# A change to a kernel

A Trainium2 kernel in raw Bass. Each change is traced through the code before it is run; then its result is given, and at the end why.

## The inputs

From the reference program:

~~~python
kernel_name = 'mk_seq_preln_d1_jaxref_r8_dc0886'
_drawn_inputs = setup_inputs
def setup_inputs(seed: int=0):
    np.random.seed(seed)
    _w = jnp.asarray
    def _L0_attn_setup():
        import jax, jax.numpy as jnp
        import numpy as np
        B, L, D = (2, 256, 128)
        H, HD = (16, 64)
        LD = 32
        key = jax.random.key(seed)
        ks = jax.random.split(key, 6)
        s = lambda fan_in: 1.0 / np.sqrt(fan_in)
        x_bld = jax.random.normal(ks[0], (B, L, D), dtype=jnp.float32)
        Wq = jax.random.normal(ks[1], (D, H, HD), dtype=jnp.float32) * s(D)
        Wkv_down = jax.random.normal(ks[2], (D, LD), dtype=jnp.float32) * s(D)
        Wk_up = jax.random.normal(ks[3], (LD, H, HD), dtype=jnp.float32) * s(LD)
        Wv_up = jax.random.normal(ks[4], (LD, H, HD), dtype=jnp.float32) * s(LD)
        Wout = jax.random.normal(ks[5], (H, HD, D), dtype=jnp.float32) * s(H * HD)
        return {'x_bld': x_bld, 'Wq': Wq, 'Wkv_down': Wkv_down, 'Wk_up': Wk_up, 'Wv_up': Wv_up, 'Wout': Wout}
    _L0_attn_in = _L0_attn_setup()
    def _L0_ffn_setup():
        import jax, jax.numpy as jnp
        import numpy as np
        TEMPERATURE = 0.5
        CAPACITY_FACTOR = 1.25
        TOP_K = 1
        key = jax.random.key(seed)
        ks = jax.random.split(key, 5)
        B, S, D, H, E = (4, 256, 128, 256, 8)
        s = 0.02
        return {'x': jax.random.normal(ks[0], (B, S, D), jnp.float32), 'gate_w': jax.random.normal(ks[1], (E, D), jnp.float32) * s, 'gate_b': jnp.zeros((E,), jnp.float32), 'rms_w': jnp.ones((E,), jnp.float32), 'w1': jax.random.normal(ks[2], (E, D, H), jnp.float32) * s, 'b1': jnp.zeros((E, H), jnp.float32), 'w2': jax.random.normal(ks[3], (E, H, D), jnp.float32) * s, 'b2': jnp.zeros((E, D), jnp.float32)}
    _L0_ffn_in = _L0_ffn_setup()
    _d = {'L0_attn_x_bld': _L0_attn_in['x_bld'], 'L0_attn_Wq': _L0_attn_in['Wq'], 'L0_attn_Wkv_down': _L0_attn_in['Wkv_down'], 'L0_attn_Wk_up': _L0_attn_in['Wk_up'], 'L0_attn_Wv_up': _L0_attn_in['Wv_up'], 'L0_attn_Wout': _L0_attn_in['Wout'], 'L0_ffn_gate_w': _L0_ffn_in['gate_w'], 'L0_ffn_gate_b': _L0_ffn_in['gate_b'], 'L0_ffn_rms_w': _L0_ffn_in['rms_w'], 'L0_ffn_w1': _L0_ffn_in['w1'], 'L0_ffn_b1': _L0_ffn_in['b1'], 'L0_ffn_w2': _L0_ffn_in['w2'], 'L0_ffn_b2': _L0_ffn_in['b2']}
    _x0 = _d['L0_attn_x_bld']
    _d['L0_attn_x_bld'] = jax.random.normal(jax.random.fold_in(jax.random.key(seed), 1), (32, 256, 128), dtype=_x0.dtype)
    del _x0
    return _d
def setup_inputs(seed=0):
    import zlib
    import numpy as np
    out = dict(_drawn_inputs(seed))
    spreads = {'L0_ffn_gate_b': (0.0, 0.1),
     'L0_ffn_rms_w': (1.0, 0.2),
     'L0_ffn_b1': (0.0, 0.1),
     'L0_ffn_b2': (0.0, 0.1)}
    factors = {}
    for name, (base, spread) in spreads.items():
        noise = np.random.default_rng([zlib.crc32(name.encode()), seed]).standard_normal(out[name].shape)
        drawn = base * np.exp(spread * noise) if base else spread * noise
        out[name] = jnp.asarray(drawn.astype(out[name].dtype))
    for name, factor in factors.items():
        out[name] = (out[name] * factor).astype(out[name].dtype)
    return out
~~~

## The kernel

This version passes the check below. Parts that the changes do not touch are left out, as marked.

~~~python
import concourse.bass as bass
from concourse import mybir
from contextlib import ExitStack
def preln_block(nc, x, Wq, Wkv, Wk_up, Wv_up, Wout, gate_w, gate_b, rms_w, w1, b1, w2, b2, out):
    F32, F32R, BF16 = mybir.dt.float32, mybir.dt.float32r, mybir.dt.bfloat16
    ALU, ACT, AX = mybir.AluOpType, mybir.ActivationFunctionType, mybir.AxisListType
    B, L, D = x.shape
    _, H, HD = Wq.shape
    C = Wkv.shape[1]
    E, _, FH = w1.shape
    P = 128
    G = P // C
    NG = H // G
    QT = L // P
    NT = B * QT
    NBUF = 3
    PR = 6
    HC = E * FH // P
# ... lines 19 to 21 left out
    SQ = NT // 4
    FIRST = SQ // 4
# ... lines 24 to 28 left out
    x_tiles = x.rearrange("b (s p) d -> p (b s) d", p=P)
    out_tiles = out.rearrange("b (s p) d -> p (b s) d", p=P)
    keep = ExitStack()
    with keep:
        def sem(name):
            return keep.enter_context(nc.semaphore(name))
        def sb(name, shape, dt=F32):
            return keep.enter_context(nc.sbuf_tensor(name, shape, dt))
        X = sb("X", [P, NT, D])
# ... lines 38 to 41 left out
        ident = sb("ident", [P, P])
        w1_raw = sb("w1_raw", [P, E, FH])
        w2_raw = sb("w2_raw", [P, HC, D])
        banks = [keep.enter_context(nc.psum_tensor(f"bank{i}", [P, 512], F32)) for i in range(2)]
        SA = keep.enter_context(nc.psum_tensor("scores_q", [P, 3, 512], F32))
        SB_ = keep.enter_context(nc.psum_tensor("scores_k", [P, 3, 512], F32))
        Qs = [sb(f"Qstack{i}", [P, H, L], F32R) for i in range(NBUF)]
        Ls = [sb(f"Lstack{i}", [P, L], F32R) for i in range(NBUF)]
        Ln = [sb(f"latent{i}", [P, QT, C], F32) for i in range(NBUF)]
        Pr = [sb(f"probs{i}", [P, PG + G * P], F32) for i in range(PR)]
        xn = sb("xn", [P, QT, D], F32)
# ... lines 53 to 55 left out
        q_hi = sb("q_hi", [P, NG, L], F32R)
        q_lo = sb("q_lo", [P, NG, L], F32R)
        qmax = sb("qmax", [P, H, QT], F32)
        m_hi = sb("m_hi", [H * QT, P], F32R)
        m_lo = sb("m_lo", [H * QT, P], F32R)
        O = sb("O", [P, NG, L], F32)
        On = sb("On", [P, NG, L], F32)
        rden = sb("rden", [P, P], F32)
        rdb = sb("rdb", [P, NG, L], F32)
        wq_sb = Pr[0][:, 0:H * HD]
        wk_sb = Pr[1][0:C, 0:H * HD]
        wv_sb = Pr[2][0:C, 0:H * HD]
        wo_sb = Pr[3][:, 0:H * HD].rearrange("p (g o) -> p g o", o=D)
        wqT = Pr[4][:, 0:H * HD].rearrange("p (g d) -> p g d", d=D)
        wkT = Pr[5][:, 0:H * C].rearrange("p (g s c) -> p g s c", s=2, c=C)
        wvT = Pr[5][:, H * C:H * C + H // 2 * C].rearrange("p (g c) -> p g c", c=C)
        wlat = sb("wlat", [P, C], F32)
        wlat_hi, wlat_lo = sb("wlat_hi", [P, 3, C], F32R), sb("wlat_lo", [P, 3, C], F32R)
        A_hi, A_lo = sb("A_hi", [P, H, C], F32R), sb("A_lo", [P, H, C], F32R)
        A_full = O[:, 0:H * C // L, :].rearrange("p t q -> p (t q)")
        Wvo = sb("Wvo", [P, NG, D], F32)
# ... lines 77 to 87 stand in the diff
        stats_done, aggr_done = sem("stats_done"), sem("aggr_done")
        xn_ready, xT_ready, xT_copied, xT_lo_done = sem("xn_ready"), sem("xT_ready"), sem("xT_copied"), sem("xT_lo_done")
        wlat_hi_done, wlat_done, A_lo_done = sem("wlat_hi_done"), sem("wlat_done"), sem("A_lo_done")
        lat_ready, lat_hi_done, lat_lo_done = sem("lat_ready"), sem("lat_hi_done"), sem("lat_lo_done")
        q_ready, q_hi_done, q_lo_done = sem("q_ready"), sem("q_hi_done"), sem("q_lo_done")
        rdb_in = sem("rdb_in")
        q_stacked = [[sem(f"q_stacked{i}_{t}") for t in range(NG)] for i in range(NBUF)]
        m_stacked = [sem(f"m_stacked{i}") for i in range(NBUF)]
        scores_ready, max_done = sem("scores_ready"), sem("max_done")
        mT_ready, mhi_done, m_done = sem("mT_ready"), sem("mhi_done"), sem("m_done")
        scoresT_ready, exp_done, masked, summed = sem("scoresT_ready"), sem("exp_done"), sem("masked"), sem("summed")
        o_ready, o_copied, d_ready, rden_done = sem("o_ready"), sem("o_copied"), sem("d_ready"), sem("rden_done")
        on_done, out_ready, x1_done, stats2_done = sem("on_done"), sem("out_ready"), sem("x1_done"), sem("stats2_done")
        def batches(eng, step):
            for i in range(B):
# ... lines 103 to 108 stand in the diff
            return SA if isinstance(b, int) and b == B - 1 and t % 2 else SB_
        def later(b, k):
            return not isinstance(b, int) or b >= k
        def turn(r, u, k):
            return r + (u + k) // NBUF, (u + k) % NBUF
        NH, RU, LAG = 4, 4, 2
        assert (B - 3) % NBUF == 2 and CH == 2 * L and D * 2 == L and E * 2 == H
        w1_hi, w1_lo = [Qs[i][:, 0:E, :] for i in (2, 0)]
        w2_hi, w2_lo = [Qs[i][:, E:2 * E, :].rearrange("p a (b d) -> p (a b) d", b=2) for i in (2, 0)]
        x_hi = [columns(q_hi, u) for u in range(2)]
        x_lo = [columns(q_lo, u) for u in range(2)]
        h_hi = [columns(Qs[1], k) for k in range(NH)]
        h_lo = [columns(Qs[1], NH + k) for k in range(NH)]
        hid = [Pr[2][:, CH * k:CH * k + CH] for k in range(NH)]
        y = [Pr[3][:, CH * u:CH * u + CH].rearrange("p (j d) -> p j d", d=D) for u in range(2)]
        b1_rows = sb("b1_rows", [HC, P], F32)
        b1_col = sb("b1_col", [P, HC], F32)
        gw = sb("gw", [E, D], F32)
        gw_parts = sb("gw_parts", [P, 2, E], F32R)
        gate_rows = sb("gate_rows", [1, 2, E], F32)
        b2_rows = sb("b2_rows", [E, D], F32)
# ... lines 130 to 132 left out
        b2_col = sb("b2_col", [D, 1], F32)
# ... lines 134 to 151 left out
        up_banks = [SB_[:, 2, :], SA[:, 0, :], SA[:, 1, :], SA[:, 2, :]]
        sum_banks = [banks[1], banks[0]]
        b1_in, gw_in, b2_in = sem("b1_in"), sem("gw_in"), sem("b2_in")
        small_ready, gwh_done, small_done, w_hi_done, w_lo_done = [sem(n_) for n_ in
            ("small_ready", "gwh_done", "small_done", "w_hi_done", "w_lo_done")]
        st2 = sb("st2", [P, CT, 6], F32)
        st2_done, aggrs_begun = sem("st2_done"), sem("aggrs_begun")
        fv = sem("fv")
        var_done, rstd2_done, xn2_done, xT2_ready, xhi_done, xlo_done = [sem(n_) for n_ in
            ("var_done", "rstd2_done", "xn2_done", "xT2_ready", "xhi_done", "xlo_done")]
        lg_ready, ms_done, rms_done, z_done, ez_done, norm_done = [sem(n_) for n_ in
            ("lg_ready", "ms_done", "rms_done", "z_done", "ez_done", "norm_done")]
        up_ready, hhi_done, hid_done, hlo_done, down_done = [sem(n_) for n_ in
            ("up_ready", "hhi_done", "hid_done", "hlo_done", "down_done")]
        gate_step, bias_added, yT_done, yT_turned, y_done = [sem(n_) for n_ in ("gate_step", "bias_added", "yT_done", "yT_turned", "y_done")]
        stored = [sem(f"stored{u}") for u in range(2)]
# ... lines 168 to 173 left out
            for c in range(NC - 2, NC):
                step(c, c // 2, c % 2, c + 1 < NC)
        def after(c, k):
            return not isinstance(c, int) or c >= k
# ... lines 178 to 200 stand in the diff
                                         src[t * C:(t + 1) * C, :, :].bitcast(F32)).then_inc(q_stacked[u][t], 16)
                def spread_sums(b):
                    sp.wait_ge(rden_done, b + 1)
                    for t in range(NG):
# ... lines 205 to 215 stand in the diff
                spread_sums(B - 1)
                def chunk_step(c, r, u, more):
                    sp.wait_ge(y_done, c + 1)
                    sp.dma_start(out_tiles[:, bass.ds(c * CT, CT), :], y[u][:, :, :]).then_inc(stored[u], 16)
                chunks(sp, chunk_step)
                for u in range(2):
                    sp.wait_ge(stored[u], 16 * (NC // 2))
            @block.gpsimd
            def _(pool):
                pool.memset(ident[:, :], 0.0).then_inc(zeroed, 1)
# ... lines 226 to 232 left out
                pool.affine_select(out=ident[:, :], in_=ident[:, :], compare_op=ALU.not_equal, fill=1.0, base=0,
                                   pattern=[[-1, P]], channel_multiplier=1).then_inc(consts, 1)
                def root(first, n, ready):
                    pool.wait_ge(var_ready, ready)
# ... lines 237 to 242 stand in the diff
                                   in_=one_t[:, :, :].rearrange("p t (w n) -> p t w n", n=2 * NG),
                                   compare_op=ALU.not_equal, fill=1.0, base=0,
                                   pattern=[[-1, 2 * NG], [0, C // (2 * NG)], [1, 2 * NG]], channel_multiplier=0).then_inc(consts, 1)
                def low_xT(b):
# ... lines 247 to 255 stand in the diff
                    blocks = Pr[(NG * u + t) % PR][:, :].rearrange("p (n q) -> p n q", q=P)
                    for part in (blocks[:, 0:2 * G:2, :], blocks[:, 2 * G:3 * G, :]):
                        ins = pool.affine_select(out=part, in_=part, compare_op=ALU.is_ge, fill=0.0, base=0,
                                                 pattern=[[0, G], [1, P]], channel_multiplier=-1)
                    ins.then_inc(masked, 1)
                def sum_probs(b, t, u):
                    blocks = Pr[(NG * u + t) % PR][:, :].rearrange("p (n q) -> p n q", q=P)
                    pool.wait_ge(masked, NG * b + t + 1)
                    pool.tensor_tensor(blocks[:, 3 * G:4 * G, :], blocks[:, 1:2 * G:2, :], blocks[:, 2 * G:3 * G, :],
                                       ALU.add).then_inc(summed, 1)
                def divide(b):
                    pool.wait_ge(o_copied, NG * b + NG)
                    pool.wait_ge(rdb_in, 16 * QT * NG * (b + 1))
                    if later(b, 1):
                        pool.wait_ge(out_ready, b)
                    pool.tensor_tensor(On[:, :, :], O[:, :, :], rdb[:, :, :], ALU.mult).then_inc(on_done, 1)
# ... lines 272 to 280 left out
                def step(i, r, u, ahead):
# ... lines 282 to 287 left out
                    mask_probs(i, 1, u)
                    if later(i, 1):
                        divide(i - 1)
                    mask_probs(i, 2, u)
# ... lines 292 to 299 stand in the diff
                def chunk_step(c, r, u, more):
                    if more:
                        rsqrt_var(c + 1, 1 - u)
                        gates(c + 1)
                chunks(pool, chunk_step)
# ... lines 305 to 323 stand in the diff
                        ins = act.activation(Wvo[:, s::2, :], SB_[:, s, 0:NG // 2 * D].rearrange("p (t o) -> p t o", o=D), ACT.Copy)
                    ins.then_inc(vo_copied, 1)
                def copy_xT(b):
                    act.wait_ge(xT_ready, b + 1)
                    act.activation(xT_hi[:, :], banks[0][:, 0:L], ACT.Copy)
                    act.activation(xnT[:, :], banks[0][:, 0:L], ACT.Copy).then_inc(xT_copied, 1)
                def high_latents(b, u):
                    act.wait_ge(lat_ready, b + 1)
                    act.activation(Ls[u][0:KS, :], banks[0][0:KS, 0:L], ACT.Copy)
                    act.activation(Ln[u][:, :, :].rearrange("p s c -> p (s c)"), banks[0][:, L:L + QT * C],
                                   ACT.Copy).then_inc(lat_hi_done, 1)
                def high_queries(b, before):
                    if before is not None:
                        for t in range(NG):
# ... lines 338 to 344 stand in the diff
                        act.dma_start(Qs[u][KS + k:KS + k + 1, :, :].rearrange("o h (s q) -> o (h s) q", q=P).bitcast(F32),
                                     src[:, :].bitcast(F32)).then_inc(m_stacked[u], 16)
                def copy_o(b, t):
                    act.wait_ge(o_ready, NG * b + t + 1)
                    if later(b, 1):
                        act.wait_ge(on_done, b)
                    act.activation(O[:, t, :], banks[int(t != 1)][:, 0:L], ACT.Copy).then_inc(o_copied, 1)
                def exps(b, t, u):
                    act.wait_ge(scoresT_ready, NG * b + t + 1)
                    if t >= 2 and later(b, 1):
                        act.wait_ge(d_ready, b)
                    if t < 2 and later(b, 2):
                        act.wait_ge(d_ready, b - 1)
# ... lines 358 to 370 stand in the diff
                stack_m(0, 0, 0)
                def step(i, r, u, ahead):
                    if ahead >= 2:
# ... lines 374 to 380 stand in the diff
                    if ahead >= 2:
                        high_latents(i + 2, (u + 2) % NBUF)
                    exps(i, 1, u)
                    if ahead == 1:
                        act.activation(w2_hi, w2_raw[:, :, :], ACT.Copy).then_inc(w_hi_done, 1)
                        act.wait_ge(small_done, 1)
                    if ahead >= 2:
                        high_queries(i + 2, turn(r, u, 1))
# ... lines 389 to 410 left out
                chunks(act, chunk_step)
            @block.vector
            def _(dve):
                dve.memset(wkT, 0.0).then_inc(k_zeroed, 1)
# ... lines 415 to 422 stand in the diff
                    dve.wait_ge(stats_done, piece + 1)
                    for k in range(first, first + n):
                        ins = dve.bn_aggr(mv[:, k, :], stats[:, k, :])
                    ins.then_inc(aggr_done, 1)
                    dve.wait_ge(aggr_done, piece + 1)
                    dve.tensor_scalar(std[:, first:first + n], mv[:, first:first + n, 1], EPS, None,
                                      ALU.add).then_inc(var_ready, 1)
                def normalize(b):
                    if later(b, 1):
                        dve.wait_ge(xT_ready, b)
                    for s in range(QT):
                        n = bass.ds(b * QT + s, 1)
                        ins = dve.tensor_scalar(xn[:, s, :], X[:, n, :].rearrange("p o d -> p (o d)"),
                                                mv[:, n, 0:1].rearrange("p o d -> p (o d)"), rstd[:, n],
                                                ALU.subtract, ALU.mult)
                    ins.then_inc(xn_ready, 1)
                def low_latents(b, u):
                    dve.wait_ge(lat_hi_done, b + 1)
                    dve.tensor_tensor(Ls[u][2 * C:KS, :], banks[0][2 * C:KS, 0:L], Ls[u][2 * C:KS, :].bitcast(F32),
                                      ALU.subtract).then_inc(lat_lo_done, 1)
                def low_queries(b, before):
                    if before is not None:
                        for t in range(NG):
# ... lines 446 to 452 stand in the diff
                    if t == 0 and later(b, 1):
                        dve.wait_ge(mT_ready, b)
                    for a_ in some:
                        dve.wait_ge(scores_ready, 3 * (NG * b + t) + a_ + 1)
                        dve.sem_inc(maxima_begun, 1)
                        for j in range(G) if a_ == 0 else range(2 * a_ - 2, 2 * a_):
                            if a_ == 0:
                                part, late = bank[:, 0, j * P:j * P + P], mask[:, P:L]
                            else:
                                part, late = bank[:, a_, j % 2 * L:j % 2 * L + L], mask[:, :]
                            ins = dve.tensor_tensor_reduce(part, part, late, 1.0, MASKED, ALU.add, ALU.max,
                                                           qmax[:, G * t + j, min(a_, 1):min(a_, 1) + 1])
                        ins.then_inc(max_done, 1)
                def split_max(b, r, u):
                    dve.wait_ge(mT_ready, b + 1)
                    if later(b, 1):
                        rr, uu = turn(r, u, -1)
                        dve.wait_ge(m_stacked[uu], 32 * (rr + 1))
                    dve.tensor_copy(m_hi[:, :], SA[0:H * QT, 0, 0:P]).then_inc(mhi_done, 1)
                    dve.wait_ge(mhi_done, b + 1)
                    dve.tensor_tensor(m_lo[:, :], SA[0:H * QT, 0, 0:P], m_hi[:, :].bitcast(F32), ALU.subtract).then_inc(m_done, 1)
                def invert_sums(b):
                    dve.wait_ge(d_ready, b + 1)
                    if later(b, 1):
                        dve.wait_ge(rdb_in, 16 * QT * NG * b)
                    dve.reciprocal(rden[:, :], banks[0][:, 0:P]).then_inc(rden_done, 1)
                def residual(b):
                    dve.wait_ge(out_ready, b + 1)
                    xb = X[:, bass.ds(b * QT, QT), :]
                    dve.tensor_tensor(xb, banks[0][:, 0:L].rearrange("p (s d) -> p s d", d=D), xb, ALU.add).then_inc(x1_done, 1)
# ... lines 483 to 503 left out
                def low_x(c, u):
                    dve.wait_ge(xhi_done, c + 1)
                    dve.tensor_tensor(x_lo[u], bank_x(c), x_hi[u].bitcast(F32), ALU.subtract).then_inc(xlo_done, 1)
                def gate_in(c):
# ... lines 508 to 514 left out
                    dve.tensor_tensor(lg2[:, :, :], lg[:, :, :], lg[:, :, :], ALU.mult).then_inc(fv, 1)
                    dve.wait_ge(fv, 6 * c + 3)
                    dve.tensor_reduce(g[:, :], lg2[:, :, :], axis=AX.X, op=ALU.add).then_inc(fv, 1)
                    dve.wait_ge(fv, 6 * c + 4)
                    dve.tensor_scalar(ms[:, :], g[:, :], 1.0 / E, 1.1920928955078125e-07, ALU.mult, ALU.add).then_inc(ms_done, 1)
                def gate_max(c):
                    dve.wait_ge(rms_done, c + 1)
                    dve.tensor_tensor(lg2[:, :, :], lg[:, :, :], rms[:, :].unsqueeze(2).to_broadcast([P, CT, E]), ALU.mult).then_inc(fv, 1)
                    dve.wait_ge(fv, 6 * c + 5)
                    dve.tensor_tensor(lg[:, :, :], lg2[:, :, :], gate_bc[:, 1:2, :].to_broadcast([P, CT, E]), ALU.mult).then_inc(fv, 1)
                    dve.wait_ge(fv, 6 * c + 6)
                    dve.tensor_reduce(zmax[:, :], lg[:, :, :], axis=AX.X, op=ALU.max).then_inc(gate_step, 1)
                    dve.wait_ge(gate_step, 5 * c + 1)
                    dve.tensor_tensor(z[:, :, :], lg[:, :, :], zmax[:, :].unsqueeze(2).to_broadcast([P, CT, E]), ALU.subtract).then_inc(z_done, 1)
                def gate_out(c, u):
                    dve.wait_ge(ez_done, c + 1)
                    dve.tensor_reduce(ms[:, :], ez[:, :, :], axis=AX.X, op=ALU.add).then_inc(gate_step, 1)
# ... lines 532 to 538 left out
                    dve.tensor_tensor(norm[u][:, :], g[:, :], ms[:, :], ALU.mult).then_inc(norm_done, 1)
                def low_hidden(c, k):
                    dve.wait_ge(hid_done, HC * c + k + 1)
                    dve.tensor_tensor(h_lo[k % NH], hid[k % NH], h_hi[k % NH].bitcast(F32),
                                      ALU.subtract).then_inc(hlo_done, 1)
# ... lines 544 to 548 left out
                def finish(c, r, u):
# ... lines 550 to 553 left out
                    for k in range(CT):
                        n = bass.ds(c * CT + k, 1)
                        ins = dve.scalar_tensor_tensor(y[u][:, k, :], bank_y[:, k * D:k * D + D], norm[u][:, k:k + 1],
                                                       X[:, n, :].rearrange("p o d -> p (o d)"), ALU.mult, ALU.add)
                    ins.then_inc(y_done, 1)
                def low_weights(k):
                    dve.wait_ge(w_hi_done, k + 1)
                    raw, high, low = ((w1_raw, w1_hi, w1_lo), (w2_raw, w2_hi, w2_lo))[k]
                    dve.tensor_tensor(low, raw[:, :, :], high.bitcast(F32), ALU.subtract).then_inc(w_lo_done, 1)
                def small_weights():
                    dve.wait_ge(small_ready, 1)
                    dve.tensor_copy(gw_parts[:, 0, :], banks[0][:, HC:HC + E]).then_inc(gwh_done, 1)
                    dve.wait_ge(gwh_done, 1)
                    dve.tensor_tensor(gw_parts[:, 1, :], banks[0][:, HC:HC + E], gw_parts[:, 0, :].bitcast(F32), ALU.subtract)
                    dve.tensor_copy(gate_bc[:, 0, :], banks[0][:, HC + E:HC + 2 * E])
                    dve.tensor_scalar(gate_bc[:, 1, :], banks[0][:, HC + 2 * E:HC + 3 * E], 2.0, None, ALU.mult)
                    dve.tensor_copy(b1_col[:, :], banks[0][:, 0:HC])
                    dve.tensor_copy(b2_col[:, :], banks[0][:, D:D + 1]).then_inc(small_done, 1)
                dve.wait_ge(lat_in, 16)
                thrice = wlat[:, :].unsqueeze(1).to_broadcast([P, 3, C])
# ... lines 574 to 613 stand in the diff
                        if t == 1 and ahead >= 2:
                            low_queries(i + 2, turn(r, u, 1))
                        if t == 1 and ahead == 1:
                            small_weights()
                        if t == 2 and ahead == 2:
# ... lines 619 to 625 left out
                            low_weights(0)
                        if t == 3 and not ahead:
                            low_weights(1)
                    if later(i, 1):
                        residual(i - 1)
# ... lines 631 to 641 stand in the diff
                    for k in range(HC):
                        if k == 2 and after(c, 1):
                            add_bias(c - 1, 1 - u)
                        if more and k == 4:
# ... lines 646 to 662 left out
                        low_hidden(c, k)
                chunks(dve, chunk_step)
                add_bias(NC - 1, 1)
                finish(NC - 1, NC // 2 - 1, 1)
# ... lines 667 to 687 stand in the diff
                    for h in range(H):
                        g, s, t, j = h // 2, h % 2, h % G, h // G
                        rows = slice(HD * s, HD * s + HD)
                        ins = pe.matmul(SB_[C * j:C * j + C, s, t // 2 * D:t // 2 * D + D], wvT[rows, g, :], wo_sb[rows, g, :],
                                        start=True, stop=True)
                    ins.then_inc(vo_ready, 1)
                def transpose_x(b):
                    pe.wait_ge(xn_ready, b + 1)
                    for s in range(QT):
                        ins = pe.transpose(banks[0][:, s * P:s * P + P], xn[:, s, :], ident[:, :])
                    ins.then_inc(xT_ready, 1)
                def latents_by_token(b):
                    pe.wait_ge(xT_copied, b + 1)
                    for s in range(QT):
                        pe.matmul(banks[0][:, L + s * C:L + s * C + C], xnT[:, s * P:s * P + P], wlat[:, :],
                                  start=True, stop=True)
                def latents(b):
                    pe.wait_ge(xT_lo_done, b + 1)
                    for m, (w, xs) in enumerate(((wlat_hi, xT_hi), (wlat_lo, xT_hi), (wlat_hi, xT_lo))):
                        ins = pe.matmul(banks[0][0:KS, 0:L], w[:, :, :].rearrange("p k c -> p (k c)"), xs[:, :],
                                        start=(m == 0), stop=(m == 2))
                    ins.then_inc(lat_ready, 1)
                def queries(b, k):
                    for t in range(2 * k, 2 * k + 2):
                        for m, (w, xs) in enumerate(((A_hi, xT_hi), (A_lo, xT_hi), (A_hi, xT_lo))):
                            ins = pe.matmul(banks[1 - k][:, t % 2 * L:t % 2 * L + L],
# ... lines 714 to 779 left out
                def transpose_max(b):
                    pe.wait_ge(max_done, 3 * NG * (b + 1))
                    pe.transpose(SA[0:H * QT, 0, 0:P], qmax[:, :, :].rearrange("p h s -> p (h s)"),
                                 ident[:, :]).then_inc(mT_ready, 1)
# ... lines 784 to 800 left out
                def up(c, k, u):
# ... lines 802 to 804 left out
                    for m, (ws, xs) in enumerate(((w1_hi, x_hi), (w1_lo, x_hi), (w1_hi, x_lo))):
                        ins = pe.matmul(up_banks[k % RU], ws[:, k // 2, unit], xs[u], start=(m == 0), stop=(m == 2))
                    ins.then_inc(up_ready, 1)
                def down(c, k, u):
                    pe.wait_ge(hid_done, HC * c + k + 1)
                    pe.wait_ge(hlo_done, HC * c + k + 1)
                    for m, (ws, hs) in enumerate(((w2_hi, h_hi), (w2_lo, h_hi), (w2_hi, h_lo))):
# ... lines 812 to 814 left out
                def turn_y(c):
# ... lines 816 to 818 left out
                    for j in range(CT):
                        ins = pe.transpose(bank_y[:, j * D:j * D + D], yT[:, j * P:j * P + P], ident[:, :])
                    ins.then_inc(yT_turned, 1)
                def turn_small():
                    pe.wait_ge(gw_in, 48)
                    pe.wait_ge(b2_in, 16)
                    pe.wait_ge(b1_in, 16)
                    pe.transpose(banks[0][:, 0:HC], b1_rows[:, :], ident[0:HC, 0:HC])
# ... lines 827 to 842 stand in the diff
                latents(1)
# ... lines 844 to 849 stand in the diff
                    pe.wait_ge(q_stacked[0][t], 16 * 3)
                    scores(0, t, 0)
                transpose_max(0)
                pe.wait_ge(q_lo_done, 4)
                def step(i, r, u, ahead):
                    r1, u1 = turn(r, u, 1)
                    for t in range(NG):
                        if ahead:
                            if not (t == 1 and ahead >= 2):
                                pe.wait_ge(q_stacked[u1][t], 16 * 3 * (r1 + 1))
                            if t == 0:
                                scores(i + 1, t, u1)
                            elif t == 1:
# ... lines 863 to 865 left out
                        if t == 0:
                            if later(i, 1):
# ... lines 868 to 870 left out
                            elif ahead:
# ... lines 872 to 882 left out
                        if t == 0 and ahead >= 2:
                            pe.wait_ge(q_stacked[u1][1], 16 * 3 * (r1 + 1))
# ... lines 885 to 897 left out
                        if t == 2:
                            if ahead >= 2:
                                pe.wait_ge(q_lo_done, 2 * i + 5)
# ... lines 901 to 903 left out
                            if ahead >= 2:
                                pe.wait_ge(q_lo_done, 2 * i + 6)
# ... lines 906 to 971 left out
~~~

## The check

Each version is built for the chip and then run in the instruction-level simulator with its race detector on. The run must end, and the outputs must be finite and agree with the reference within bounds. A version can fail by a data race, a semaphore race, a deadlock, NaN or inf, wrong values, a read of memory that it has not written, or a refusal by the build. The simulator fills memory that was never written with NaN and refuses most reads of bytes that still belong to an earlier tile.

## Change 1, to the kernel above

~~~diff
--- before.py
+++ after.py
@@ -77,11 +77,15 @@
         mask = sb("mask", [P, L])
         one_t = sb("one_t", [P, 2 * NG, C], F32)
         neg_half = sb("neg_half", [P, SQ], F32)
-        x_in = [sem(f"x_in{i}") for i in range(5)]
-        wq_in, wk_in, wo_in, lat_in, ffn_in = sem("wq_in"), sem("wk_in"), sem("wo_in"), sem("lat_in"), sem("ffn_in")
+        PIECES = NT // FIRST
+        HEAD = 4
+        x_in = [sem(f"x_in{i}") for i in range(PIECES)]
+        wq_in, wk_in, wv_in, wo_in = [sem(f"wq_in{i}") for i in range(2)], sem("wk_in"), sem("wv_in"), sem("wo_in")
+        lat_in, ffn_in = sem("lat_in"), sem("ffn_in")
         consts, zeroed = sem("consts"), sem("zeroed")
         ones_set, selects_begun = sem("ones_set"), sem("selects_begun")
-        k_zeroed, wT_ready, wT_copied, v_copied = sem("k_zeroed"), sem("wT_ready"), sem("wT_copied"), sem("v_copied")
+        k_zeroed, kT_ready, qT_ready, vT_ready = sem("k_zeroed"), sem("kT_ready"), sem("qT_ready"), sem("vT_ready")
+        kT_copied, qT_copied, v_copied = sem("kT_copied"), sem("qT_copied"), sem("v_copied")
         A_ready, A_copied, vo_ready, vo_copied = sem("A_ready"), sem("A_copied"), sem("vo_ready"), sem("vo_copied")
         var_ready, rstd_done = sem("var_ready"), sem("rstd_done")
         maxima_begun = sem("maxima_begun")
@@ -103,6 +107,8 @@
                 step(i, i // NBUF, i % NBUF, min(3, B - 1 - i))
         def columns(t, k):
             return t[:, 2 * k:2 * k + 2, :].rearrange("p a q -> p (a q)")
+        def queries_of(b):
+            return (On[:, :, :].bitcast(F32R), rdb[:, :, :].bitcast(F32R)) if b == 1 else (q_hi, q_lo)
         def query_banks(b, t):
             return SB_ if isinstance(b, int) and b == 0 and t % 2 else SA
         def score_banks(b, t):
@@ -178,23 +184,34 @@
         with nc.Block() as block:
             @block.sync
             def _(sp):
+                half = H * HD // 2
+                sp.dma_start(wk_sb, Wk_up.rearrange("c h k -> c (h k)")).then_inc(wk_in, 16)
                 sp.dma_start(X[:, 0:FIRST, :], x_tiles[:, 0:FIRST, :]).then_inc(x_in[0], 16)
-                sp.dma_start(wq_sb, Wq.rearrange("d h k -> d (h k)")).then_inc(wq_in, 16)
-                sp.dma_start(wk_sb, Wk_up.rearrange("c h k -> c (h k)")).then_inc(wk_in, 16)
-                sp.dma_start(wv_sb, Wv_up.rearrange("c h k -> c (h k)")).then_inc(wk_in, 16)
-                sp.dma_start(X[:, FIRST:SQ, :], x_tiles[:, FIRST:SQ, :]).then_inc(x_in[1], 16)
+                for n in range(2):
+                    sp.dma_start(wq_sb[:, half * n:half * n + half],
+                                 Wq.rearrange("d h k -> d (h k)")[:, half * n:half * n + half]).then_inc(wq_in[n], 16)
+                def load_x(n):
+                    sp.dma_start(X[:, FIRST * n:FIRST * n + FIRST, :], x_tiles[:, FIRST * n:FIRST * n + FIRST, :]).then_inc(x_in[n], 16)
+                load_x(1)
+                sp.dma_start(wv_sb, Wv_up.rearrange("c h k -> c (h k)")).then_inc(wv_in, 16)
                 sp.dma_start(wo_sb, Wout.rearrange("(g a) k o -> (a k) g o", a=2)).then_inc(wo_in, 16)
-                for n in range(1, 4):
-                    sp.dma_start(X[:, SQ * n:SQ * n + SQ, :], x_tiles[:, SQ * n:SQ * n + SQ, :]).then_inc(x_in[n + 1], 16)
-                sp.dma_start(w1_raw[:, :, :], w1.rearrange("e d f -> d e f")).then_inc(ffn_in, 16)
-                sp.dma_start(w2_raw[:, :, :], w2.rearrange("e (a p) d -> p (e a) d", p=P)).then_inc(ffn_in, 16)
-                sp.dma_start(gw[:, :], gate_w).then_inc(gw_in, 16)
-                sp.dma_start(gate_rows[:, 0, :], gate_b.rearrange("(o e) -> o e", o=1)).then_inc(gw_in, 16)
-                sp.dma_start(gate_rows[:, 1, :], rms_w.rearrange("(o e) -> o e", o=1)).then_inc(gw_in, 16)
-                sp.dma_start(b2_rows[:, :], b2).then_inc(b2_in, 16)
-                sp.dma_start(b1_rows[:, :], b1.rearrange("e (a p) -> (e a) p", p=P)).then_inc(b1_in, 16)
+                for n in range(2, HEAD):
+                    load_x(n)
+                def load_w(n):
+                    e, a = n % 4 * 2, n % 4 * 4
+                    if n < 4:
+                        sp.dma_start(w1_raw[:, e:e + 2, :], w1.rearrange("e d f -> d e f")[:, e:e + 2, :]).then_inc(ffn_in, 16)
+                    else:
+                        sp.dma_start(w2_raw[:, a:a + 4, :], w2.rearrange("e (a p) d -> p (e a) d", p=P)[:, a:a + 4, :]).then_inc(ffn_in, 16)
+                def load_small():
+                    sp.dma_start(gw[:, :], gate_w).then_inc(gw_in, 16)
+                    sp.dma_start(gate_rows[:, 0, :], gate_b.rearrange("(o e) -> o e", o=1)).then_inc(gw_in, 16)
+                    sp.dma_start(gate_rows[:, 1, :], rms_w.rearrange("(o e) -> o e", o=1)).then_inc(gw_in, 16)
+                    sp.dma_start(b2_rows[:, :], b2).then_inc(b2_in, 16)
+                    sp.dma_start(b1_rows[:, :], b1.rearrange("e (a p) -> (e a) p", p=P)).then_inc(b1_in, 16)
                 def stack_q(b, r, u):
-                    for k, src, done in ((0, q_hi, q_hi_done), (2, q_hi, q_hi_done), (1, q_lo, q_lo_done)):
+                    hi, lo = queries_of(b)
+                    for k, src, done in ((0, hi, q_hi_done), (2, hi, q_hi_done), (1, lo, q_lo_done)):
                         sp.wait_ge(done, 2 * b + 2)
                         for t in range(NG):
                             sp.dma_start(Qs[u][k * C:(k + 1) * C, G * t:G * t + G, :].bitcast(F32),
@@ -205,11 +222,24 @@
                         for s in range(QT):
                             sp.dma_start(rdb[:, t, s * P:s * P + P],
                                          rden[NG * s + t::2 * NG, :].unsqueeze(1).to_broadcast([P // (2 * NG), 2 * NG, P])).then_inc(rdb_in, 16)
-                stack_q(0, 0, 0)
-                stack_q(1, 0, 1)
+                def stack_first(b):
+                    hi, lo = queries_of(b)
+                    for t in range(NG):
+                        for k, src, done in ((0, hi, q_hi_done), (2, hi, q_hi_done), (1, lo, q_lo_done)):
+                            sp.wait_ge(done, 2 * b + t // 2 + 1)
+                            sp.dma_start(Qs[b][k * C:(k + 1) * C, G * t:G * t + G, :].bitcast(F32),
+                                         src[t * C:(t + 1) * C, :, :].bitcast(F32)).then_inc(q_stacked[b][t], 16)
+                stack_first(0)
+                stack_first(1)
                 def step(i, r, u, ahead):
                     if later(i, 1):
                         spread_sums(i - 1)
+                    if HEAD + i < PIECES:
+                        load_x(HEAD + i)
+                    elif HEAD + i < PIECES + 8:
+                        load_w(HEAD + i - PIECES)
+                    elif HEAD + i == PIECES + 8:
+                        load_small()
                     if ahead >= 2:
                         stack_q(i + 2, *turn(r, u, 2))
                 batches(sp, step)
@@ -237,6 +267,8 @@
                     pool.tensor_tensor(rstd[:, first:first + n], std[:, first:first + n], neg_half[:, 0:n],
                                        ALU.pow).then_inc(rstd_done, 1)
                 root(0, FIRST, 1)
+                def root_piece(n):
+                    root(FIRST * n, FIRST, n + 1)
                 pool.affine_select(out=mask[:, :], in_=mask[:, :], compare_op=ALU.is_ge, fill=MASKED, base=P,
                                    pattern=[[-1, L]], channel_multiplier=1).then_inc(consts, 1)
                 pool.affine_select(out=one_t[:, :, :].rearrange("p t (w n) -> p t w n", n=2 * NG),
@@ -247,9 +279,10 @@
                     pool.wait_ge(xT_copied, b + 1)
                     pool.tensor_tensor(xT_lo[:, :], xnT[:, :], xT_hi[:, :].bitcast(F32), ALU.subtract).then_inc(xT_lo_done, 1)
                 low_xT(0)
-                root(FIRST, SQ - FIRST, 2)
+                root_piece(1)
                 low_xT(1)
-                root(SQ, SQ, 4)
+                for n in range(2, HEAD):
+                    root_piece(n)
                 def mask_probs(b, t, u):
                     pool.wait_ge(exp_done, NG * b + t + 1)
                     pool.sem_inc(selects_begun, 1)
@@ -292,8 +325,8 @@
                     sum_probs(i, 1, u)
                     sum_probs(i, 2, u)
                     mask_probs(i, 3, u)
-                    if isinstance(i, int) and i in (1, 2):
-                        root(SQ * (i + 1), SQ, 4 * i + 3)
+                    if HEAD + i < PIECES:
+                        root_piece(HEAD + i)
                 batches(pool, step)
                 divide(B - 1)
                 gates(0)
@@ -305,19 +338,24 @@
             @block.scalar
             def _(act):
                 act.dma_start(wlat[:, :], Wkv).then_inc(lat_in, 16)
-                act.wait_ge(wT_ready, 1)
                 act.wait_ge(k_zeroed, 1)
                 act.wait_ge(zeroed, 7)
-                act.activation(wqT, SB_[:, 0:2, :].rearrange("p a (g d) -> p (a g) d", d=D), ACT.Copy).then_inc(wT_copied, 1)
+                act.wait_ge(kT_ready, 1)
                 for s in range(2):
                     half = slice(HD * s, HD * s + HD)
-                    act.activation(wkT[half, :, s, :], SB_[half, 2, 0:H // 2 * C].rearrange("p (g c) -> p g c", c=C),
-                                   ACT.Copy).then_inc(wT_copied, 1)
-                act.activation(wvT, SB_[:, 2, H // 2 * C:H * C].rearrange("p (g c) -> p g c", c=C), ACT.Copy).then_inc(v_copied, 1)
+                    ins = act.activation(wkT[half, :, s, :], SB_[half, 2, 0:H // 2 * C].rearrange("p (g c) -> p g c", c=C), ACT.Copy)
+                ins.then_inc(kT_copied, 1)
+                for n in range(2):
+                    act.wait_ge(qT_ready, n + 1)
+                    act.activation(wqT[:, 4 * n:4 * n + 4, :], SB_[:, n, :].rearrange("p (g d) -> p g d", d=D),
+                                   ACT.Copy).then_inc(qT_copied, 1)
+                def copy_v():
+                    act.wait_ge(vT_ready, 1)
+                    act.activation(wvT, SB_[:, 2, H // 2 * C:H * C].rearrange("p (g c) -> p g c", c=C), ACT.Copy).then_inc(v_copied, 1)
                 def copy_A():
                     act.wait_ge(A_ready, 1)
-                    act.activation(A_hi[:, :, :].rearrange("p h c -> p (h c)"), SA[:, 0, :], ACT.Copy, scale=float(HD) ** -0.5)
-                    act.activation(A_full, SA[:, 0, :], ACT.Copy, scale=float(HD) ** -0.5).then_inc(A_copied, 1)
+                    act.activation(A_hi[:, :, :].rearrange("p h c -> p (h c)"), SA[:, 0, :], ACT.Copy,
+                                   scale=float(HD) ** -0.5).then_inc(A_copied, 1)
                 def copy_vo():
                     act.wait_ge(vo_ready, 1)
                     for s in range(2):
@@ -338,7 +376,7 @@
                             act.wait_ge(q_stacked[before[1]][t], 16 * 3 * (before[0] + 1))
                     for k in range(2):
                         act.wait_ge(q_ready, 2 * b + k + 1)
-                        act.activation(columns(q_hi, k), banks[1 - k][:, :], ACT.Copy).then_inc(q_hi_done, 1)
+                        act.activation(columns(queries_of(b)[0], k), banks[1 - k][:, :], ACT.Copy).then_inc(q_hi_done, 1)
                 def stack_m(b, r, u):
                     act.wait_ge(m_done, b + 1)
                     for k, src in enumerate((m_hi, m_lo)):
@@ -358,13 +396,14 @@
                     bank = score_banks(b, t)
                     act.activation(Pr[(NG * u + t) % PR][:, 0:PG], bank[:, :, :].rearrange("p a q -> p (a q)"), ACT.Exp).then_inc(exp_done, 1)
                 copy_xT(0)
+                copy_A()
                 high_latents(0, 0)
-                copy_A()
+                copy_v()
                 high_queries(0, None)
-                copy_vo()
                 copy_xT(1)
                 high_latents(1, 1)
-                high_queries(1, (0, 0))
+                high_queries(1, None)
+                copy_vo()
                 def high_x(c, u):
                     act.wait_ge(xT2_ready, c + 1)
                     act.activation(x_hi[u], bank_x(c), ACT.Copy).then_inc(xhi_done, 1)
@@ -374,7 +413,7 @@
                         copy_xT(i + 2)
                     exps(i, 0, u)
                     if ahead == 1:
-                        act.wait_ge(ffn_in, 32)
+                        act.wait_ge(ffn_in, 16 * 8)
                         act.activation(w1_hi, w1_raw[:, :, :], ACT.Copy).then_inc(w_hi_done, 1)
                     if not ahead:
                         high_x(0, 0)
@@ -415,8 +454,9 @@
                 for u in range(NBUF):
                     ins = dve.memset(Ls[u][KS:P, :].bitcast(F32), -1.0)
                 ins.then_inc(ones_set, 1)
-                def token_stats(piece, load, first, n):
-                    dve.wait_ge(x_in[load], 16)
+                def token_stats(piece):
+                    first, n = FIRST * piece, FIRST
+                    dve.wait_ge(x_in[piece], 16)
                     for k in range(first, first + n):
                         ins = dve.bn_stats(stats[:, k, :], X[:, k, :])
                     ins.then_inc(stats_done, 1)
@@ -446,7 +486,8 @@
                             dve.wait_ge(q_stacked[before[1]][t], 16 * 3 * (before[0] + 1))
                     for k in range(2):
                         dve.wait_ge(q_hi_done, 2 * b + k + 1)
-                        dve.tensor_tensor(columns(q_lo, k), banks[1 - k][:, :], columns(q_hi, k).bitcast(F32),
+                        hi, lo = queries_of(b)
+                        dve.tensor_tensor(columns(lo, k), banks[1 - k][:, :], columns(hi, k).bitcast(F32),
                                           ALU.subtract).then_inc(q_lo_done, 1)
                 def maxima(b, t, some=(0, 1, 2)):
                     bank = query_banks(b, t)
@@ -574,40 +615,38 @@
                 dve.tensor_copy(wlat_hi[:, :, :], thrice).then_inc(wlat_hi_done, 1)
                 dve.wait_ge(wlat_hi_done, 1)
                 dve.tensor_tensor(wlat_lo[:, :, :], thrice, wlat_hi[:, :, :].bitcast(F32), ALU.subtract).then_inc(wlat_done, 1)
-                token_stats(0, 0, 0, FIRST)
+                token_stats(0)
                 dve.wait_ge(consts, 1)
                 dve.wait_ge(rstd_done, 1)
                 normalize(0)
+                token_stats(1)
                 normalize(1)
+                dve.wait_ge(A_copied, 1)
+                dve.scalar_tensor_tensor(A_lo[:, :, :].rearrange("p h c -> p (h c)"), SA[:, 0, :], float(HD) ** -0.5,
+                                         A_hi[:, :, :].rearrange("p h c -> p (h c)").bitcast(F32), ALU.mult,
+                                         ALU.subtract).then_inc(A_lo_done, 1)
                 low_latents(0, 0)
-                token_stats(1, 1, FIRST, SQ - FIRST)
-                dve.wait_ge(A_copied, 1)
-                dve.tensor_tensor(A_lo[:, :, :].rearrange("p h c -> p (h c)"), A_full,
-                                  A_hi[:, :, :].rearrange("p h c -> p (h c)").bitcast(F32), ALU.subtract).then_inc(A_lo_done, 1)
                 low_queries(0, None)
-                token_stats(2, 2, SQ, SQ // 2)
+                token_stats(2)
                 low_latents(1, 1)
-                token_stats(3, 2, SQ + SQ // 2, SQ // 2)
-                token_stats(4, 3, 2 * SQ, SQ // 2)
-                low_queries(1, (0, 0))
+                low_queries(1, None)
                 dve.wait_ge(rstd_done, 2)
                 normalize(2)
                 dve.wait_ge(consts, 3)
-                for t in range(NG):
-                    maxima(0, t)
+                maxima(0, 0)
+                maxima(0, 1)
+                token_stats(3)
+                maxima(0, 2)
+                maxima(0, 3)
                 split_max(0, 0, 0)
-                def late_stats(p):
-                    first = 2 * SQ + SQ // 2 + SQ // 4 * p
-                    token_stats(5 + p, 1 + first // SQ, first, SQ // 4)
                 def step(i, r, u, ahead):
+                    if HEAD + i < PIECES:
+                        token_stats(HEAD + i)
                     if later(i, 1):
                         invert_sums(i - 1)
                     for t in range(NG):
                         if ahead:
                             maxima(i + 1, t, (1, 2) if t == 1 and ahead >= 2 else (0, 1, 2))
-                        if t == 0 and not later(i, 1):
-                            for p in range(3):
-                                late_stats(p)
                         if t == 0 and ahead >= 2:
                             maxima(i + 1, 1, (0,))
                             low_latents(i + 2, (u + 2) % NBUF)
@@ -631,11 +670,8 @@
                     if ahead:
                         split_max(i + 1, *turn(r, u, 1))
                     if ahead >= 3:
-                        if later(i, NBUF):
-                            dve.wait_ge(rstd_done, 5)
+                        dve.wait_ge(rstd_done, (i + 3) * QT // FIRST + 1)
                         normalize(i + 3)
-                    if not later(i, 3):
-                        late_stats(3 + i)
                 batches(dve, step)
                 invert_sums(B - 1)
                 def chunk_step(c, r, u, more):
@@ -667,21 +703,23 @@
             @block.tensor
             def _(pe):
                 pe.wait_ge(consts, 1)
-                pe.wait_ge(wq_in, 16)
-                for g in range(H // 2):
-                    pe.transpose(SB_[:, g // 4, g % 4 * D:g % 4 * D + D], wq_sb[:, g * P:g * P + P], ident[:, :])
-                pe.wait_ge(wk_in, 32)
-                for v, w in enumerate((wk_sb, wv_sb)):
+                def turn_small_weights(v, w):
                     for g in range(H // 2):
                         at = (v * H // 2 + g) * C
                         ins = pe.transpose(SB_[:, 2, at:at + C], w[:, g * P:g * P + P], ident[0:C, 0:C])
-                ins.then_inc(wT_ready, 1)
-                def weights_A():
-                    pe.wait_ge(wT_copied, 3)
-                    for g in range(H // 2):
+                    ins.then_inc((kT_ready, vT_ready)[v], 1)
+                def turn_queries(n):
+                    pe.wait_ge(wq_in[n], 16)
+                    for g in range(H // 4):
+                        ins = pe.transpose(SB_[:, n, g * D:g * D + D], wq_sb[:, (4 * n + g) * P:(4 * n + g) * P + P], ident[:, :])
+                    ins.then_inc(qT_ready, 1)
+                def weights_A(n):
+                    pe.wait_ge(qT_copied, n + 1)
+                    for g in range(4 * n, 4 * n + 4):
                         ins = pe.matmul(SA[:, 0, g * 2 * C:g * 2 * C + 2 * C], wqT[:, g, :],
                                         wkT[:, g, :, :].rearrange("p s c -> p (s c)"), start=True, stop=True)
-                    ins.then_inc(A_ready, 1)
+                    if n == 1:
+                        ins.then_inc(A_ready, 1)
                 def weights_vo():
                     pe.wait_ge(wo_in, 16)
                     pe.wait_ge(v_copied, 1)
@@ -827,16 +865,23 @@
                     pe.transpose(banks[0][:, HC:HC + E], gw[:, :], ident[0:E, 0:E])
                     pe.matmul(banks[0][:, HC + E:HC + 3 * E], ones[0:1, :], gate_rows[:, :, :].rearrange("o a e -> o (a e)"), start=True, stop=True)
                     pe.matmul(banks[0][:, D:D + 1], b2_rows[:, :], ones[:, 0:1], start=True, stop=True).then_inc(small_ready, 1)
+                pe.wait_ge(wk_in, 16)
+                turn_small_weights(0, wk_sb)
+                turn_queries(0)
+                turn_queries(1)
+                pe.wait_ge(kT_copied, 1)
+                weights_A(0)
                 transpose_x(0)
+                weights_A(1)
                 pe.wait_ge(wlat_done, 1)
                 latents_by_token(0)
                 latents(0)
-                weights_A()
+                pe.wait_ge(wv_in, 16)
+                turn_small_weights(1, wv_sb)
                 pe.wait_ge(A_lo_done, 1)
                 queries(0, 0)
                 pe.wait_ge(lat_lo_done, 1)
                 queries(0, 1)
-                weights_vo()
                 pe.wait_ge(q_lo_done, 2)
                 transpose_x(1)
                 latents_by_token(1)
@@ -844,6 +889,7 @@
                 queries(1, 0)
                 pe.wait_ge(lat_lo_done, 2)
                 queries(1, 1)
+                weights_vo()
                 pe.wait_ge(ones_set, 1)
                 pe.wait_ge(vo_copied, 1)
                 for t in range(NG):
~~~

### Trace

1. The diff, hunk by hunk.
- Semaphores: `x_in` becomes 16 entries (`PIECES = NT // FIRST`, 64 // 4), with `HEAD = 4`. `wq_in` is split in two, `wv_in` is new, and the kT/qT/vT ready and copied semaphores replace `wT_ready` and `wT_copied`.
- `queries_of(b)`: batch 1 uses `On` and `rdb`, bitcast to F32R, in place of `q_hi` and `q_lo`.
- SP: new load order, pieces of X (4 tiles each), weights in 8 pieces, `load_small`, `stack_first`, and loads inside `step` after `spread_sums`.
- Pool: `root_piece(n)` per piece, in the head and at the end of each step.
- ACT: the wkT copy comes first, then two wqT copies, then `copy_v`; `A_full` is no longer written; `copy_vo` moves later; `ffn_in` is waited to 128.
- DVE: `token_stats(piece)`, `A_lo` by `scalar_tensor_tensor`, new head order, `token_stats(HEAD + i)` at the start of each step, and a new `rstd_done` wait.
- PE: transposes are split into `turn_small_weights` and `turn_queries`, `weights_A` into halves; `weights_vo` moves behind `queries(1, 1)`.

2. Constants: B=32, L=256, QT=2, NT=64, SQ=16, FIRST=4, C=32, G=4, NG=4. `batches` runs `for i in range(B)` with `step(i, i // NBUF, i % NBUF, min(3, B - 1 - i))`, so `i` is a Python integer and every new comparison on it is legal.

3. Weight preparation. Could the v transposes hit bank 2 of `SB_` while ACT copies the k half? PE executes `pe.wait_ge(kT_copied, 1)` before `weights_A(0)`, and `turn_small_weights(1, wv_sb)` comes later. `kT_copied` sits on the second k copy, and ACT is strict FIFO. The q transposes use banks 0 and 1, away from the bank 2 copy. `weights_A(n)` waits for `qT_copied` n+1. ACT waits for `k_zeroed` before writing wkT. These orders hold.

4. `A_lo`: DVE reads `SA[:, 0, :]` after `A_copied`, which ACT raises on its read of the same bank; PE raised `A_ready` after the second half of the products. PE does not return to SA before `A_lo_done`, which it awaits ahead of `queries(0, 0)`. There is one PSUM tensor input and one SBUF input, which the Trainium skill's PSUM page allows (at most one from PSUM). The scale times the bank minus `A_hi` is the old value.

5. vo: `weights_vo` writes banks 0 and 1 of `SB_` after both qT copies. It waits for `v_copied`, and `copy_v` precedes `high_queries(0, None)`, so it does not wait on anything later. `copy_vo` follows `high_queries(1, None)`, whose producers are issued before `weights_vo` on PE. PE then waits for `vo_copied` before the first scores. There is no cycle.

6. Batch 1's queries. `high_queries(1, None)` writes `On` in halves, `low_queries` writes `rdb`, and `stack_first(1)` reads them after `q_hi_done` and `q_lo_done` reach 3 and 4 (2+t//2+1). Dropping the wait on the batch 0 stacking is matched by the separate buffers. The next writer of `rdb` is `spread_sums(0)` on SP, behind `rden_done` 1, which needs `d_ready` 1. PE's step 0 has waits for `q_stacked[u1][t]` with u1=1; the exact place of the sums matmul is in left-out lines, so this point is not fully settled.

7. Norm statistics. Piece n covers tiles 4n..4n+3. `normalize(0)` and `normalize(1)` read tiles 0..3, after `rstd_done` 1. `normalize(2)` reads tiles 4 and 5, after 2. In step i the wait is (i+3)*2//4+1: i=0 gives 2 (tiles 6, 7, piece 1), i=1 gives 3 (tiles 8, 9, piece 2), i=28 gives 16 (tiles 62, 63, piece 15). The counts are right. Pool's head waits for `var_ready` 3 and 4, met by `token_stats(2)` and `token_stats(3)` in DVE's head.

8. Who loads the X pieces? SP's head loads pieces 0, 1, 2, 3. Step 0 loads 4, step 1 loads 5, and step 11 loads 15. Steps 12 to 19 load the eight weight pieces (8 × 16 = 128, matching `16 * 8`) and step 20 the small ones, ahead of step 30, where ACT needs ffn. Each piece is loaded once. The question left is whether DVE's read of piece 4+i can be met from where its load is issued.

9. Step 0. SP: `later(0, 1)` is false, so `load_x(4)` goes out after `stack_first(1)`. DVE: `token_stats(4)` waits for `x_in[4]` 16, with no further condition. This is met.

10. Step 1 on SP, in order: `spread_sums(0)`, whose first line is `sp.wait_ge(rden_done, b + 1)`, so `rden_done` >= 1; only after its DMAs comes `load_x(5)`, which raises `x_in[5]`.
Step 1 on DVE, in order: `token_stats(HEAD + i)` = `token_stats(5)`, with `dve.wait_ge(x_in[piece], 16)` on `x_in[5]`; only then `invert_sums(0)`, which raises `rden_done` to 1 through `dve.reciprocal(...).then_inc(rden_done, 1)`.

11. Can another instruction break this? `x_in[5]` is raised only by `load_x(5)`; the head loop `range(2, HEAD)` stops at 3. `rden_done` is raised only in `invert_sums` among printed lines, and that is called for batch i-1 in step i. DVE step 0 skips it. Both waits are on single in-order instruction streams, so neither engine passes its own wait. SP waits for DVE's later instruction and DVE waits for SP's later instruction: a closed cycle.

12. The old order did not have this cycle: all X loads were issued in SP's prologue, before any `spread_sums`. The diff moved them behind that wait while placing the statistics in front of `invert_sums`.

13. Consequences: Pool's `root_piece(5)` and everything after also stall, and no output is stored. The rest of step 0 has no dependence on piece 5, so the stop comes in step 1.

14. Weighing: the SP/DVE cycle on `rden_done` and `x_in[5]` is certain on every schedule. The reuse of `rdb` in step 6 is at most a possible race, and its second writer lies behind `rden_done` 1, which never arrives. The forecast is a deadlock in batch step 1.

Verdict before the run: it deadlocks (chance of passing: 3 in 100).

### Result

The version failed with a data race.

~~~text
RaceCondition: Single-core race (core 0)
WRITE(q_hi) without proper synchronization with prior op READ(q_hi) that updates q_stacked0_0 to 32, but this WRITE only waited on q_stacked0_0 >= 0. The prior op is SDMA packets on HWDGE queue of SP (qSPDynamicHW) engines 0,1,2,3,4,5,6,7,8,9,10,11,12,13,14,15 (#10 on engine 0).
Prior Instruction I-64 :  SP DMACopy wait:S[q_hi_done]>=1 out=[dt.float32@Qstack0_set+262144:[[4096, 32], [1, 1024]]] in=[dt.float32@q_hi_set:[[1024, 32], [1, 1024]]] queue=qSPDynamicHW mode=Copy oob_is_err=True cce_op=AluOpType.bypass single_packet=False ant_dge_precooked=False  update:S[q_stacked0_0]+=16
Current Instruction I-1931 : ACT Activation wait:S[q_ready]>=2 out=[dt.float32r@q_hi_set+512:[[1024, 128], [1, 512]]] in=[dt.float32@bank0_set:[[512, 128], [1, 512]], 0, 1, 0] func=ActivationFunctionType.Copy  update:S[q_hi_done]++1
~~~

## Trying a fix

Prior I-64 is an SP copy from `q_hi` into `Qstack0`, released by `q_hi_done` >= 1. Current I-1931 is ACT writing `q_hi` at +512, the second half, after `q_ready` >= 2. `stack_first` waits for `2 * b + t // 2 + 1`, so 1 at b=0, t=0, yet `src[t*C:(t+1)*C, :, :]` takes 32 partitions and all 1024 columns. `columns` makes halves by column, on every partition; `t` here selects partitions, so each copy needs both halves. The changed wait set this off, for `q_lo`, `On` and `rdb` too. A repair must supply count `2 * b + 2` at that one line, since delaying ACT would leave the copy reading an unwritten half. Steps 10 and 11 also hold: `load_x(5)` and `rden_done` 1 form a cycle, so loads must go ahead of `spread_sums`.

~~~diff
--- before.py
+++ after.py
@@ -227,5 +227,5 @@
                     for t in range(NG):
                         for k, src, done in ((0, hi, q_hi_done), (2, hi, q_hi_done), (1, lo, q_lo_done)):
-                            sp.wait_ge(done, 2 * b + t // 2 + 1)
+                            sp.wait_ge(done, 2 * b + 2)
                             sp.dma_start(Qs[b][k * C:(k + 1) * C, G * t:G * t + G, :].bitcast(F32),
                                          src[t * C:(t + 1) * C, :, :].bitcast(F32)).then_inc(q_stacked[b][t], 16)
@@ -233,6 +233,4 @@
                 stack_first(1)
                 def step(i, r, u, ahead):
-                    if later(i, 1):
-                        spread_sums(i - 1)
                     if HEAD + i < PIECES:
                         load_x(HEAD + i)
@@ -241,4 +239,6 @@
                     elif HEAD + i == PIECES + 8:
                         load_small()
+                    if later(i, 1):
+                        spread_sums(i - 1)
                     if ahead >= 2:
                         stack_q(i + 2, *turn(r, u, 2))
~~~

Each first stacking copy now follows both halves of its source, in all four buffers. `load_x(5)` now needs only step 0's `stack_q(2)`, whose `q_lo_done` 6 DVE raises in its own step 0, so the cycle opens; later steps repeat this. The remaining risk is the reuse of `On` and `rdb`: PE's step 0 awaits batch 1's stacking, and `d_ready` 1 likely comes later, in a left-out line. The printed counts of `rstd_done` and `ffn_in` fit, so a pass is likely. Chance of passing: 84 in 100.

The patched version passed the check.

The run confirms that both hunks together give a passing version in the simulator; the patched version was not run on a chip. The wait cures the race and gives up the start of stacking after the first half. It is not the only repair, as "A repair must supply count `2 * b + 2` at that one line" has it: copies split by column, each behind the count of its own half, would also be ordered, with the `q_stacked` counts raised to match. The wait hunk was not tested alone, so the cycle is not proven by a run. The cause says "so loads must go ahead of `spread_sums`"; placing `token_stats` behind `invert_sums` in DVE's step would open it too. The forecast guessed at left-out lines for `d_ready`.

## Why change 1 failed

The rule comes from the code: a wait or an explicit drain must cover every write to the bytes read. The earlier kernel was protected by the count `2 * b + 2` in `stack_q`. A chip is exposed as well: the Trainium skill's DMA page puts the wait on the issuing sequencer, so after value 1 the engines may copy a half not yet written. For the cycle, the rule is that no engine may wait for what another issues only behind a wait for something that the first engine in turn issues only after its own wait.

The trace in hindsight. Step 6 went wrong. It wrote that `stack_first(1)` reads "after `q_hi_done` and `q_lo_done` reach 3 and 4 (2+t//2+1)" and never set that count against the shape of the source. It assumed that `t` selects the same halves in the read as `k` does in the write. The slices of `columns` and `src` show the mismatch before any run. Batch 0's copies were not traced at all.

The cycle of steps 10 and 11 does follow from the printed lines. No run showed it, because the race belongs to batch 0's preparation and was reported first. The patched version does not have it: in step 1 SP issues `load_x(5)` ahead of `spread_sums(0)`. Step 14 erred in ranking the cycle first.

To carry over. When a wait for a whole tensor is relaxed to a per-part count, compare the axis along which the producer's increments divide the tensor with the axis that the consumer slices, and check the full extent of each read.
